# A change to a kernel

A Trainium2 kernel in Tile for eight cores. Each change is traced through the code before it is run; then its result is given, and at the end why.

## The inputs

From the reference program:

~~~python
kernel_name = 'mk_xattn_ffn_d1_seqx_r4_f50d2b'
~~~

The reference program's inputs, by name, type and shape, before any split over the cores:

~~~text
x: bfloat16 [8, 256, 512]
ctx_2048: bfloat16 [8, 256, 512]
mask_Bx1x2048_fk1: bfloat16 [8, 1, 512]
L0_xattn_Wq: bfloat16 [256, 256]
L0_xattn_bq: bfloat16 [256]
L0_xattn_Wk: bfloat16 [256, 256]
L0_xattn_bk: bfloat16 [256]
L0_xattn_Wv: bfloat16 [256, 256]
L0_xattn_bv: bfloat16 [256]
L0_ffn_gate_w: bfloat16 [8, 512]
L0_ffn_w1: bfloat16 [8, 704, 512]
L0_ffn_w2: bfloat16 [8, 512, 352]
~~~

## The kernel

This version passes the check below.

~~~python
from collections import deque
import numpy as np
import ml_dtypes
from concourse import bass, mybir
F32 = mybir.dt.float32
F32R = mybir.dt.float32r
BF = mybir.dt.bfloat16
I32 = mybir.dt.int32
AF = mybir.ActivationFunctionType
ALU = mybir.AluOpType
AX = mybir.AxisListType
NE = 8
CAP = 56
IOFF = (0, 128, 224)
def input_shard_spec():
    ax = ("core_a", "core_b", "hbm")
    return {"x": (ax, None, None), "ctx_2048": (ax, None, None), "mask_Bx1x2048_fk1": (ax, None, None)}
def kernel(tc, ins, outs):
    nc = tc.nc
    V, A, G, T = nc.vector, nc.scalar, nc.gpsimd, nc.tensor
    x, ctx, mask = ins["x"], ins["ctx_2048"], ins["mask_Bx1x2048_fk1"]
    Wq, Wk, Wv = ins["L0_xattn_Wq"], ins["L0_xattn_Wk"], ins["L0_xattn_Wv"]
    bq, bk, bv = ins["L0_xattn_bq"], ins["L0_xattn_bk"], ins["L0_xattn_bv"]
    gw, w1, w2 = ins["L0_ffn_gate_w"], ins["L0_ffn_w1"], ins["L0_ffn_w2"]
    out = outs[0]
    cst = np.zeros((128, 128 + 128 + CAP), np.float32)
    cst[:, 0:128] = np.eye(128)
    cst[:, 128:256] = np.triu(np.ones((128, 128)), 1)
    cst[:, 256:] = np.arange(1, CAP + 1)[None, :]
    cst_d = nc.inline_tensor(cst.astype(ml_dtypes.bfloat16), name="c_bf")
    cf = np.zeros((128, 140), np.float32)
    cf[:, 0:128] = np.eye(128)
    cf[:, 132:140] = np.arange(128)[:, None] // 16 == np.arange(8)[None, :]
    cf[:, 128:132] = (np.arange(128)[:, None] // 16) % 4 == np.arange(4)[None, :]
    cf_d = nc.inline_tensor(cf, name="c_f32")
    with (
        tc.sbuf_pool(name="const", bufs=1) as cp,
        tc.sbuf_pool(name="work", bufs=2) as wp,
        tc.sbuf_pool(name="ffn", bufs=3) as fp,
        tc.psum_pool(name="ps_av", bufs=1) as ps_av,
        tc.psum_pool(name="ps_m", bufs=1) as ps_m,
        tc.psum_pool(name="ps_gu", bufs=2) as ps_gu,
        tc.manual_schedule(engines={mybir.EngineType.PE, mybir.EngineType.Activation, mybir.EngineType.DVE, mybir.EngineType.Pool}),
    ):
        ep_open = tc.sbuf_pool(name="exp", bufs=14)
        ep = ep_open.__enter__()
        sc_open = tc.psum_pool(name="ps_sc", bufs=2)
        ps_sc = sc_open.__enter__()
        ps_l = None
        def ct(shape, dt, name):
            return cp.tile(shape, dt, name=name)
        cs = ct([128, 2, 512], BF, "cs")
        xs = ct([128, 2, 512], BF, "xs")
        nc.sync.dma_start(out=xs[:, 0, :], in_=x[0, 0:128, :])
        nc.scalar.dma_start(out=xs[:, 1, :], in_=x[0, 128:256, :])
        nc.scalar.dma_start(out=cs[:], in_=ctx[0].rearrange("(k p) t -> p k t", p=128))
        wT = {}
        for nm, w in (("k", Wk), ("q", Wq), ("v", Wv)):
            wT[nm] = ct([128, 2, 256], BF, "wT" + nm)
            nc.sync.dma_start_transpose(out=wT[nm][:], in_=w[:, :])
        junk = ct([128, 256], BF, "junk")
        V.memset(junk[:], 0.0)
        gws = ct([8, 512], BF, "gws")
        bb = ct([128, 2, 2], BF, "bb")
        mT = ct([128, 4], BF, "mT")
        cfs = ct([128, 140], F32, "cfs")
        with nc.allow_non_contiguous_dma("tiny"):
            nc.gpsimd.dma_start(out=bb[:, 1, :], in_=bk.rearrange("(k p) -> p k", p=128))
            nc.gpsimd.dma_start(out=bb[:, 0, :], in_=bq.rearrange("(k p) -> p k", p=128))
        nc.gpsimd.dma_start(out=cfs[:], in_=cf_d[:, :])
        with nc.allow_non_contiguous_dma("tiny"):
            nc.gpsimd.dma_start(out=mT[:], in_=mask[0].rearrange("o (k p) -> p (o k)", p=128))
        nc.scalar.dma_start(out=gws[:], in_=gw[:, :])
        ident32, hm, hm8 = cfs[:, 0:128], cfs[:, 128:132], cfs[:, 132:140]
        bvB = ct([128, 256], BF, "bvB")
        nc.gpsimd.dma_start(out=bvB[:], in_=bv.rearrange("(o c) -> o c", o=1).broadcast_to([128, 256]))
        cb = ct([128, 256 + CAP], BF, "cb")
        nc.gpsimd.dma_start(out=cb[:], in_=cst_d[:, :])
        ident, utri, iota1 = cb[:, 0:128], cb[:, 128:256], cb[:, 256 : 256 + CAP]
        ident32r = ct([128, 128], F32R, "ident32r")
        xT = ct([128, 4, 256], BF, "xT")
        nc.sync.dma_start_transpose(out=xT[:], in_=x[0])
        w1f = w1.rearrange("e o h -> (e o) h")
        w2f = w2.rearrange("e h i -> (e h) i")
        w1A = ct([128, 4, 4, 1408], BF, "w1A")
        w1P = [w1A[:, p] for p in range(4)]
        w2A = ct([128, 4, 3, 1024], BF, "w2A")
        w2P = [w2A[:, p] for p in range(4)]
        for p in range(4):
            nc.sync.dma_start_transpose(out=w1P[p], in_=w1f[1408 * p : 1408 * p + 1408, :])
            nc.sync.dma_start_transpose(out=w2P[p][:, 0:2, :], in_=w2f[1024 * p : 1024 * p + 1024, 0:256])
            nc.sync.dma_start_transpose(out=w2P[p][:, 2:3, :], in_=w2f[1024 * p : 1024 * p + 1024, 224:352])
        wps = ps_av.tile([128, 512], F32, name="wps", tag="av")
        for _ in range(18):
            T.matmul(wps[:, 0:256], lhsT=junk[:, 0:128], rhs=junk[:], start=True, stop=True)
        tw = ct([1, 1], F32, "tw")
        V.memset(tw[:], 1.0)
        tw2 = ct([1, 1], F32, "tw2")
        A.activation(out=tw2[:], in_=tw[:], func=AF.Exp)
        mhalf = ct([128, 2], F32, "mhalf")
        V.memset(mhalf[:], -0.5)
        vaug = ct([128, 4, 16, 32], BF, "vaug")
        V.memset(vaug[:, 0:2], 0.0)
        st = ct([128, 2, 6], F32, "st")
        mv = ct([128, 2, 2], F32, "mv")
        for k in range(2):
            V.bn_stats(out=st[:, k, :], in_=xs[:, k, :])
        for k in range(2):
            V.bn_aggr(out=mv[:, k, :], in_=st[:, k, :])
        rs = ct([128, 2], F32, "rs")
        V.tensor_scalar_add(out=rs[:], in0=mv[:, :, 1], scalar1=1e-5)
        G.tensor_tensor(out=rs[:], in0=rs[:], in1=mhalf[:], op=ALU.pow)
        G.memset(vaug[:, 2:4, :, 17:32], 0.0)
        xn = ct([128, 2, 512], BF, "xn")
        for k in range(2):
            V.tensor_scalar(out=xn[:, k, :], in0=xs[:, k, :], scalar1=mv[:, k, 0:1], scalar2=rs[:, k : k + 1],
                            op0=ALU.subtract, op1=ALU.mult)
        bcol = ct([128, 2, 2], F32, "bcol")
        V.tensor_copy(out=bcol[:], in_=bb[:])
        bm0 = ct([128, 1], F32, "bm0")
        V.tensor_tensor(out=bm0[:], in0=bcol[:, 0, 0:1], in1=hm[:, 0:1], op=ALU.mult)
        def pad_rows(p):
            G.memset(w2P[p][0:32, 2, :], 0.0)
        kT = [ct([128, 512], BF, f"kT{b}") for b in range(2)]
        qf = [None, ct([128, 512], BF, "qf")]
        qz = [[ct([128, 512], BF, f"qz{b}_{j}") for j in range(4)] for b in range(2)]
        qps = []
        def project(b, i):
            nm, src = (("q", xn), ("k", cs))[i]
            ps = ps_gu.tile([128, 512], F32, name="proj", tag="gu")
            for k in range(2):
                T.matmul(ps[:], lhsT=wT[nm][:, k, 128 * b : 128 * b + 128], rhs=src[:, k, :], start=(k == 0), stop=(k == 1))
            bc = bcol[:, i, b : b + 1]
            if i:
                if b == 0:
                    A.activation(out=kT[b][:], in_=ps[:], func=AF.Identity, bias=bc)
                else:
                    V.tensor_scalar_add(out=kT[b][:], in0=ps[:], scalar1=bc)
            elif b == 0:
                A.activation(out=qz[b][0][:, 0:256], in_=ps[:, 0:256], func=AF.Identity, bias=bm0[:], scale=hm[:, 0:1])
                V.tensor_scalar(out=qz[b][0][:, 256:], in0=ps[:, 256:], scalar1=bc, scalar2=hm[:, 0:1], op0=ALU.add, op1=ALU.mult)
                qps.append(ps)
            else:
                V.tensor_scalar_add(out=qf[b][:], in0=ps[:], scalar1=bc)
        def split_heads(b, j):
            if b:
                V.tensor_scalar(out=qz[b][j][:], in0=qf[b][:], scalar1=hm[:, j : j + 1], scalar2=None, op0=ALU.mult)
            else:
                V.tensor_scalar(out=qz[b][j][:], in0=qps[0][:], scalar1=bcol[:, 0, 0:1], scalar2=hm[:, j : j + 1], op0=ALU.add, op1=ALU.mult)
        project(0, 1)
        project(0, 0)
        wps2 = ps_m.tile([128, 512], F32, name="wps2", tag="m")
        for _ in range(10):
            T.matmul(wps2[:, 0:256], lhsT=junk[:, 0:128], rhs=junk[:], start=True, stop=True)
        split_heads(0, 1)
        mTf = ct([128, 4], F32, "mTf")
        V.tensor_copy(out=mTf[:], in_=mT[:])
        V.tensor_copy(out=ident32r[:], in_=ident32)
        bvm = ct([128, 4, 256], BF, "bvm")
        def make_v(s):
            ps = (ps_m, ps_gu)[s % 2].tile([128, 512], F32, name="vps", tag=("m", "gu")[s % 2])
            V.tensor_scalar(out=bvm[:, s, :], in0=bvB[:], scalar1=mTf[:, s : s + 1], scalar2=None, op0=ALU.mult)
            G.tensor_copy(out=vaug[:, s, :, 16:17], in_=mT[:, s : s + 1].unsqueeze(1).broadcast_to([128, 16, 1]))
            for k in range(2):
                T.matmul(ps[:, 0:256], lhsT=cs[:, k, 128 * s : 128 * s + 128], rhs=wT["v"][:, k, :], start=(k == 0), stop=(k == 1))
            V.scalar_tensor_tensor(out=vaug[:, s, :, 0:16], in0=ps[:, 0:256].rearrange("p (h d) -> p h d", d=16),
                                   scalar=mTf[:, s : s + 1],
                                   in1=bvm[:, s, :].rearrange("p (h d) -> p h d", d=16), op0=ALU.mult, op1=ALU.add)
        es = {}
        def score(k, pr):
            g, s = divmod(k, 4)
            b, j = g // 2, 2 * (g % 2) + pr
            sc = ps_sc.tile([128, 2, 512], F32, name="sc", tag="sc")
            for i in range(2):
                T.matmul(sc[:, i, :], lhsT=kT[b][64 * i : 64 * i + 64, 128 * s : 128 * s + 128],
                         rhs=qz[b][j][64 * i : 64 * i + 64, :], start=True, stop=True)
            e = ep.tile([128, 2, 512], BF, name="e", tag="e")
            A.activation(out=e[:], in_=sc[:], func=AF.Exp, scale=0.25)
            es[k, pr] = e
        xTr = ct([128, 4, 256], F32R, "xTr")
        at = [ct([128, 4, 128], F32R, f"at{p}") for p in range(2)]
        dens = ct([128, 4, 4, 4], F32, "dens")
        avs = {}
        def attend(k):
            g, s = divmod(k, 4)
            b, u = divmod(g, 2)
            if s == 0:
                avs[g] = ps_av.tile([128, 512], F32, name="av", tag="av")
            av = avs[g]
            for pr in range(2):
                for i in range(2):
                    o = 32 * (2 * i + pr)
                    T.matmul(av[o : o + 32, :], lhsT=vaug[:, s, 8 * b + 2 * u + pr + 4 * i, :], rhs=es[k, pr][:, i, :],
                             start=(s == 0), stop=(s == 3))
            if s == 3:
                ao = wp.tile([128, 512], F32R, name="ao")
                if calm[0]:
                    A.copy(out=ao[:, 0:256], in_=av[:, 0:256])
                    V.tensor_copy(out=ao[:, 256:], in_=av[:, 256:])
                else:
                    V.tensor_copy(out=ao[:], in_=av[:])
                avs[g] = ao
        def turn(g):
            b, u = divmod(g, 2)
            ao = avs[g]
            tp = ps_av.tile([128, 512], F32, name="tp", tag="av")
            for t in range(4):
                T.transpose(tp[:, 128 * t : 128 * t + 128].bitcast(F32R), ao[:, 128 * t : 128 * t + 128], ident32r[:])
            dn = dens[:, g]
            V.tensor_scalar_max(out=dn, in0=tp[:].rearrange("p (t j d) -> p t j d", t=4, j=4)[:, :, :, 16], scalar1=1e-30)
            rd = wp.tile([128, 4, 4], F32, name="rd")
            V.reciprocal(out=rd[:], in_=dn)
            V.tensor_tensor(out=rd[:], in0=rd[:], in1=mTf[:].unsqueeze(2).broadcast_to([128, 4, 4]), op=ALU.mult)
            tv = tp[:].rearrange("p (m r d) -> p m r d", m=8, r=2)[:, :, :, 0:16]
            own = at[b][:].rearrange("p t (i c) -> p (t i) c", i=2)[:, :, 32 * u : 32 * u + 32]
            V.tensor_tensor(out=own.rearrange("p m (r d) -> p m r d", r=2), in0=tv,
                            in1=rd[:].rearrange("p t (i r) -> p (t i) r", i=2).unsqueeze(3).broadcast_to([128, 8, 2, 16]), op=ALU.mult)
        gT = ct([128, 4, 8], F32R, "gT")
        gc = ct([8, 512], F32, "gc")
        def make_gate():
            G.tensor_copy(out=xTr[:], in_=xT[:])
            gst = ct([8, 6], F32, "gst")
            gmv = ct([8, 2], F32, "gmv")
            V.bn_stats(out=gst[:], in_=gws[:])
            V.bn_aggr(out=gmv[:], in_=gst[:])
            V.tensor_scalar(out=gc[:], in0=gws[:], scalar1=gmv[:, 0:1], scalar2=None, op0=ALU.subtract)
        def turn_gate():
            gps = ps_m.tile([128, 512], F32, name="gps", tag="m")
            for k in range(4):
                T.transpose(gps[:, 8 * k : 8 * k + 8], gc[:, 128 * k : 128 * k + 128], ident32[0:8, 0:8])
            V.tensor_copy(out=gT[:], in_=gps[:, 0:32].rearrange("p (k e) -> p k e", k=4))
        lgx = ct([128, 2, 8], F32, "lgx")
        def gate_x(p):
            ps = ps_gu.tile([128, 512], F32, name="lgx", tag="gu")
            for k in range(4):
                T.matmul(ps[:, 0:8], lhsT=xTr[:, k, 128 * p : 128 * p + 128], rhs=gT[:, k, :], start=(k == 0), stop=(k == 3))
            V.tensor_copy(out=lgx[:, p, :], in_=ps[:, 0:8])
        ovf = ct([128, 2, 8], BF, "ovf")
        ones = ct([128, 128], BF, "ones")
        G.memset(ones[:], 1.0)
        bad = ct([1, 16], F32, "bad")
        bads = ct([1, 8, 16], F32, "bads")
        alarm = ct([1, 1], I32, "alarm")
        NC = 80
        group = [list(range(8))]
        told = []
        def check():
            good = ct([128, NC], BF, "good")
            hi = ct([128, 64], BF, "hi")
            dn = dens[:].rearrange("p a b c -> p (a b c)")
            G.tensor_scalar(out=hi[:], in0=dn, scalar1=1e18, scalar2=None, op0=ALU.is_le)
            G.tensor_scalar(out=good[:, 0:64], in0=dn, scalar1=1e-18, scalar2=None, op0=ALU.is_ge)
            G.tensor_tensor(out=good[:, 0:64], in0=good[:, 0:64], in1=hi[:], op=ALU.mult)
            G.tensor_scalar(out=good[:, 64:80], in0=ovf[:].rearrange("p a e -> p (a e)"), scalar1=float(CAP), scalar2=None, op0=ALU.is_le)
            told.append(good)
        def tell():
            good = told.pop()
            tot = ps_av.tile([128, 512], F32, name="tot", tag="av")
            T.matmul(tot[:, 0:NC], lhsT=ones[:], rhs=good[:], start=True, stop=True)
            cnt = ct([1, 1], F32, "cnt")
            V.reduce_sum(out=cnt[:], in_=tot[0:1, 0:NC], axis=AX.X)
            V.tensor_scalar(out=bad[:], in0=cnt[:].broadcast_to([1, 16]), scalar1=128.0 * NC - 0.5, scalar2=None, op0=ALU.is_lt)
            told.append(tc.collective(replica_groups=group, shared_outs=[bads[:]], sems=1))
            cc = told[0].__enter__()
            told.append(cc)
            told.append(cc.remote_dma_broadcast_einops(bads[:], bad[:], remote_sem=cc.sems[0], repeat="R p f -> S p R f"))
        def heard():
            block, cc, inc = told
            cc.wait_inc(cc.sems[0], inc, acquire=[bads[:]])
            block.__exit__(None, None, None)
            V.reduce_max(out=alarm[:], in_=bads[:].rearrange("p r f -> p (r f)"), axis=AX.X)
        def alarm_flag():
            return nc.values_load(alarm[0:1, 0:1], min_val=0, max_val=1)
        every = [[ct([128, 8, 256], BF, f"every{p}{h}") for h in range(2)] for p in range(2)]
        def ship(p, h, zz):
            e = every[p][h]
            with tc.collective(replica_groups=group, shared_outs=[e[:]], sems=1) as cc:
                inc = cc.remote_dma_broadcast_einops(e[:], zz, remote_sem=cc.sems[0], repeat="R p f -> S p R f")
                cc.wait_inc(cc.sems[0], inc, acquire=[e[:]])
            nc.sync.dma_start(out=out[:, 128 * p : 128 * p + 128, 256 * h : 256 * h + 256].rearrange("r p f -> p r f"), in_=e[:])
        def redo(flag):
            ep_open.__exit__(None, None, None)
            rp_open = tc.sbuf_pool(name="redo", bufs=1)
            rp = rp_open.__enter__()
            def rt(shape, dt, name):
                return rp.tile(shape, dt, name=name)
            with tc.If(flag > 0):
                mk = rt([128, 512], F32, "mk")
                off = rt([128, 512], F32, "off")
                mps = ps_l.tile([128, 512], F32, name="mps", tag="l")
                for c in range(4):
                    T.matmul(mps[:, 128 * c : 128 * c + 128], lhsT=mT[:, c : c + 1].broadcast_to([128, 128]), rhs=ident, start=True, stop=True)
                V.tensor_copy(out=mk[:], in_=mps[:])
                V.tensor_scalar(out=off[:], in0=mk[:], scalar1=-1.0, scalar2=1e6, op0=ALU.add, op1=ALU.mult)
                atf = rt([128, 2, 4, 128], F32R, "atf")
                qs = rt([128, 2, 512], BF, "qs")
                ks = rt([128, 2, 512], BF, "ks")
                for b in range(2):
                    V.tensor_copy(out=ks[:, b, :], in_=kT[b][:])
                    V.tensor_copy(out=qs[:, b, :], in_=qz[b][0][:])
                    for j in range(1, 4):
                        V.tensor_tensor(out=qs[:, b, :], in0=qs[:, b, :], in1=qz[b][j][:], op=ALU.add)
                with tc.For_i(0, 2) as b:
                    with tc.For_i(0, 8) as h:
                        qh = rp.tile([128, 512], BF, name="qh")
                        V.tensor_scalar(out=qh[:], in0=qs[:, bass.ds(b, 1), :].rearrange("p o t -> p (o t)"),
                                        scalar1=hm8[:, bass.ds(h, 1)], scalar2=None, op0=ALU.mult)
                        for t in range(4):
                            ss = ps_l.tile([128, 512], F32, name="ss", tag="l")
                            T.matmul(ss[:], lhsT=qh[:, 128 * t : 128 * t + 128], rhs=ks[:, bass.ds(b, 1), :].rearrange("p o t -> p (o t)"),
                                     start=True, stop=True)
                            d = rp.tile([128, 512], F32, name="d")
                            V.scalar_tensor_tensor(out=d[:], in0=ss[:], scalar=0.25, in1=mk[:], op0=ALU.mult, op1=ALU.mult)
                            V.tensor_tensor(out=d[:], in0=d[:], in1=off[:], op=ALU.add)
                            top = rp.tile([128, 1], F32, name="top")
                            V.reduce_max(out=top[:], in_=d[:], axis=AX.X)
                            V.tensor_scalar(out=top[:], in0=top[:], scalar1=-1.0, scalar2=None, op0=ALU.mult)
                            ex = rp.tile([128, 512], BF, name="ex")
                            A.activation(out=ex[:], in_=d[:], func=AF.Exp, bias=top[:])
                            ept = ps_l.tile([128, 512], F32, name="ept", tag="l")[:, :].bitcast(BF)
                            for c in range(4):
                                T.transpose(ept[:, 128 * c : 128 * c + 128], ex[:, 128 * c : 128 * c + 128], ident)
                            exT = rp.tile([128, 4, 128], BF, name="exT")
                            V.tensor_copy(out=exT[:], in_=ept[:, 0:512].rearrange("p (c t) -> p c t", c=4))
                            avf = ps_l.tile([128, 512], F32, name="avf", tag="l")
                            for c in range(4):
                                T.matmul(avf[:, 0:32], lhsT=exT[:, c, :], rhs=vaug[:, c, bass.ds(8 * b + h, 1), :].rearrange("p o d -> p (o d)"),
                                         start=(c == 0), stop=(c == 3))
                            rf = rp.tile([128, 1], F32, name="rf")
                            V.tensor_scalar_max(out=rf[:], in0=avf[:, 16:17], scalar1=1e-30)
                            V.reciprocal(out=rf[:], in_=rf[:])
                            V.tensor_scalar(out=atf[:, bass.ds(b, 1), t, bass.ds(16 * h, 16)].rearrange("p o d -> p (o d)"), in0=avf[:, 0:16],
                                            scalar1=rf[:], scalar2=mTf[:, t : t + 1], op0=ALU.mult, op1=ALU.mult)
                zf = rt([128, 2, 512], F32, "zf")
                cwf = rt([128, 2, 8], F32, "cwf")
                xbT = rt([128, 2, 4, 128], BF, "xbT")
                for p in range(2):
                    lf = ps_l.tile([128, 512], F32, name="lf", tag="l")
                    yf = ps_l.tile([128, 512], F32, name="yf", tag="l")
                    for k in range(4):
                        T.matmul(lf[:, 0:8], lhsT=xTr[:, k, 128 * p : 128 * p + 128], rhs=gT[:, k, :], start=(k == 0), stop=False)
                    for k in range(4):
                        T.matmul(lf[:, 0:8], lhsT=atf[:, p, k, :], rhs=gT[:, k, :], start=False, stop=(k == 3))
                    for k in range(4):
                        T.transpose(yf[:, 128 * k : 128 * k + 128].bitcast(F32R), atf[:, p, k, :], ident32r[:])
                    lgf = rp.tile([128, 8], F32, name="lgf")
                    V.tensor_copy(out=lgf[:], in_=lf[:, 0:8])
                    mf = rp.tile([128, 8], F32, name="mf")
                    V.max(out=mf[:], in_=lgf[:])
                    sf = rp.tile([128, 8], F32, name="sf")
                    V.tensor_scalar(out=sf[:], in0=lgf[:], scalar1=mf[:, 1:2], scalar2=None, op0=ALU.is_ge)
                    V.tensor_tensor(out=zf[:, p, :], in0=yf[:], in1=xs[:, p, :], op=ALU.add)
                    bsf = rp.tile([128, 6], F32, name="bsf")
                    bmf = rp.tile([128, 2], F32, name="bmf")
                    V.bn_stats(out=bsf[:], in_=zf[:, p, :])
                    V.bn_aggr(out=bmf[:], in_=bsf[:])
                    r = rp.tile([128, 1], F32, name="rsf")
                    V.tensor_scalar_add(out=r[:], in0=bmf[:, 1:2], scalar1=1e-5)
                    G.tensor_tensor(out=r[:], in0=r[:], in1=mhalf[:, 0:1], op=ALU.pow)
                    nf = rp.tile([128, 1], F32, name="nf")
                    V.tensor_scalar(out=nf[:], in0=mf[:, 0:1], scalar1=r[:], scalar2=-1.0, op0=ALU.mult, op1=ALU.mult)
                    cf_ = cwf[:, p, :]
                    A.activation(out=cf_, in_=lgf[:], func=AF.Exp, bias=nf[:], scale=r[:])
                    V.tensor_tensor(out=cf_, in0=cf_, in1=sf[:], op=ALU.mult)
                    uf = rp.tile([128, 1], F32, name="uf")
                    V.reduce_sum(out=uf[:], in_=cf_, axis=AX.X)
                    V.reciprocal(out=uf[:], in_=uf[:])
                    V.tensor_scalar(out=cf_, in0=cf_, scalar1=uf[:], scalar2=0.5, op0=ALU.mult, op1=ALU.mult)
                    xf = rp.tile([128, 512], BF, name="xf")
                    V.tensor_scalar(out=xf[:], in0=zf[:, p, :], scalar1=bmf[:, 0:1], scalar2=r[:], op0=ALU.subtract, op1=ALU.mult)
                    xp = ps_l.tile([128, 512], F32, name="xp", tag="l")[:, :].bitcast(BF)
                    for k in range(4):
                        T.transpose(xp[:, 128 * k : 128 * k + 128], xf[:, 128 * k : 128 * k + 128], ident)
                    V.tensor_copy(out=xbT[:, p], in_=xp[:, 0:512].rearrange("p (k t) -> p k t", k=4))
                with tc.For_i(0, 4) as q:
                    with tc.For_i(0, 2) as p:
                        with tc.For_i(0, 2) as ee:
                            gf = [ps_l.tile([128, 512], F32, name=f"gf{h}", tag="l") for h in range(2)]
                            for h in range(2):
                                for k in range(4):
                                    T.matmul(gf[h][:, 0:352], lhsT=xbT[:, bass.ds(p, 1), k, :].rearrange("p o t -> p (o t)"),
                                             rhs=w1A[:, bass.ds(q, 1), k, bass.ds(704 * ee + 352 * h, 352)].rearrange("p o t -> p (o t)"), start=(k == 0), stop=(k == 3))
                            tf = rp.tile([128, 352], F32, name="tf")
                            A.activation(out=tf[:], in_=gf[0][:, 0:352], func=AF.Tanh, scale=0.5)
                            V.scalar_tensor_tensor(out=tf[:], in0=tf[:], scalar=1.0, in1=gf[0][:, 0:352], op0=ALU.add, op1=ALU.mult)
                            af = rp.tile([128, 352], BF, name="af")
                            V.tensor_tensor(out=af[:], in0=tf[:], in1=gf[1][:, 0:352], op=ALU.mult)
                            ap = ps_l.tile([128, 512], F32, name="ap", tag="l")[:, :].bitcast(BF)
                            for i in range(3):
                                T.transpose(ap[:, 128 * i : 128 * i + 128], af[:, IOFF[i] : IOFF[i] + 128], ident)
                            aT = rp.tile([128, 3, 128], BF, name="aT")
                            V.tensor_copy(out=aT[:], in_=ap[:, 0:384].rearrange("p (i t) -> p i t", i=3))
                            yq = ps_l.tile([128, 512], F32, name="yq", tag="l")
                            for i in range(3):
                                T.matmul(yq[:], lhsT=aT[:, i, :], rhs=w2A[:, bass.ds(q, 1), i, bass.ds(512 * ee, 512)].rearrange("p o t -> p (o t)"), start=(i == 0), stop=(i == 2))
                            zs = zf[:, bass.ds(p, 1), :].rearrange("p o t -> p (o t)")
                            V.scalar_tensor_tensor(out=zs, in0=yq[:], scalar=cwf[:, bass.ds(p, 1), bass.ds(ee + 2 * q, 1)].rearrange("p o t -> p (o t)"),
                                                   in1=zs, op0=ALU.mult, op1=ALU.add)
                zb = rt([128, 2, 512], BF, "zb")
                V.tensor_copy(out=zb[:], in_=zf[:])
                for p in range(2):
                    for h in range(2):
                        ship(p, h, zb[:, p, 256 * h : 256 * h + 256])
            rp_open.__exit__(None, None, None)
        later = []
        flag = []
        calm = [False]
        def settle():
            todo = later[:]
            later.clear()
            for f in todo:
                f()
        def ffn(p):
            late = p == 1
            cyc = [0]
            def bank(name):
                if not late:
                    return ps_m.tile([128, 512], F32, name=name, tag="m")[:, :]
                if name not in ("yp", "op", "tps"):
                    return ps_l.tile([128, 512], F32, name=name, tag="l")[:, :]
                cyc[0] += 1
                if cyc[0] % 2:
                    return ps_av.tile([128, 512], F32, name=name, tag="av")[:, :]
                return ps_m.tile([128, 512], F32, name=name, tag="m")[:, :]
            def gu_bank():
                if late:
                    return ps_l.tile([128, 2, 256], F32, name="gu2", tag="l")[:, :, :]
                cyc[0] += 1
                if calm[0] and cyc[0] % 3 == 0:
                    return ps_l.tile([128, 2, 256], F32, name="gu2", tag="l")[:, :, :]
                return ps_gu.tile([128, 2, 256], F32, name="gu", tag="gu")[:, :, :]
            small = bank if late else (lambda name: ps_gu.tile([128, 512], F32, name=name, tag="gu")[:, :])
            yps = bank("yps")
            T.matmul(yps, lhsT=ident, rhs=xs[:, p, :], start=True, stop=False)
            lps = small("lps")
            for k in range(4):
                T.matmul(lps[:, 0:8], lhsT=at[p][:, k, :], rhs=gT[:, k, :], start=(k == 0), stop=(k == 3))
            for k in range(4):
                T.matmul(yps[:, 128 * k : 128 * k + 128], lhsT=at[p][:, k, :], rhs=ident32r[:], start=False, stop=(k == 3))
            lg = wp.tile([128, 8], F32, name="lg")
            V.tensor_tensor(out=lg[:], in0=lps[:, 0:8], in1=lgx[:, p, :], op=ALU.add)
            mx = wp.tile([128, 8], F32, name="mx")
            V.max(out=mx[:], in_=lg[:])
            sel = wp.tile([128, 8], BF, name="sel")
            V.tensor_scalar(out=sel[:], in0=lg[:], scalar1=mx[:, 1:2], scalar2=None, op0=ALU.is_ge)
            bst = wp.tile([128, 6], F32, name="bst")
            bmv = wp.tile([128, 2], F32, name="bmv")
            V.bn_stats(out=bst[:], in_=yps)
            V.bn_aggr(out=bmv[:], in_=bst[:])
            r = wp.tile([128, 1], F32, name="r")
            V.tensor_scalar_add(out=r[:], in0=bmv[:, 1:2], scalar1=1e-5)
            G.tensor_tensor(out=r[:], in0=r[:], in1=mhalf[:, 0:1], op=ALU.pow)
            y1 = wp.tile([128, 512], F32, name="y1")
            (A.copy if late else V.tensor_copy)(out=y1[:], in_=yps)
            yield 0.7, 0.9
            cps = small("cum")
            T.matmul(cps[:, 0:8], lhsT=utri, rhs=sel[:], start=True, stop=True)
            posm = ovf[:, p, :]
            V.scalar_tensor_tensor(out=posm, in0=cps[:, 0:8], scalar=1.0, in1=sel[:], op0=ALU.add, op1=ALU.mult)
            P = wp.tile([128, 8, CAP], BF, name="P")
            def place(a, b):
                V.tensor_tensor(out=P[:, a:b, :], in0=iota1.unsqueeze(1).broadcast_to([128, b - a, CAP]),
                                in1=posm[:, a:b].unsqueeze(2).broadcast_to([128, b - a, CAP]), op=ALU.is_equal)
            place(0, 2)
            xb = wp.tile([128, 512], BF, name="xb")
            if late:
                nb = wp.tile([128, 1], F32, name="nb")
                V.tensor_scalar(out=nb[:], in0=bmv[:, 0:1], scalar1=r[:], scalar2=-1.0, op0=ALU.mult, op1=ALU.mult)
                A.activation(out=xb[:], in_=y1[:], func=AF.Identity, bias=nb[:], scale=r[:])
            else:
                V.tensor_scalar(out=xb[:], in0=y1[:], scalar1=bmv[:, 0:1], scalar2=r[:], op0=ALU.subtract, op1=ALU.mult)
            place(2, 8)
            nm = wp.tile([128, 1], F32, name="nm")
            V.tensor_scalar(out=nm[:], in0=mx[:, 0:1], scalar1=r[:], scalar2=-1.0, op0=ALU.mult, op1=ALU.mult)
            yield 0.1, 1.7
            xds = {}
            def dispatch(q):
                dps = bank("dps") if late or calm[0] or q != 1 else small("dps")
                for k in range(4):
                    T.matmul(dps[:, 2 * CAP * k : 2 * CAP * (k + 1)], lhsT=xb[:, 128 * k : 128 * k + 128],
                             rhs=P[:, 2 * q : 2 * q + 2, :].rearrange("p e c -> p (e c)"), start=True, stop=True)
                xd = fp.tile([128, 4, 2 * CAP], BF, name=f"xd{p}", bufs=4)
                src = dps[:, 0 : 8 * CAP].rearrange("p (k c) -> p k c", k=4)
                if calm[0]:
                    A.activation(out=xd[:], in_=src, func=AF.Copy)
                else:
                    V.tensor_copy(out=xd[:], in_=src)
                xds[q] = xd
            acs = {}
            def up(e):
                w, xd, c0 = w1P[e // 2], xds[e // 2], CAP * (e % 2)
                gu = gu_bank()
                th = fp.tile([128, 3 * CAP], F32, name=f"th{p}")
                def evac():
                    A.activation(out=th[:], in_=gu[:, 0, 0 : 3 * CAP], func=AF.Tanh, scale=0.5)
                    a1 = fp.tile([128, 3 * CAP], F32, name=f"a1{p}")
                    V.scalar_tensor_tensor(out=a1[:], in0=th[:], scalar=1.0, in1=gu[:, 0, 0 : 3 * CAP], op0=ALU.add, op1=ALU.mult)
                    ac = fp.tile([128, 3 * CAP], BF, name=f"ac{p}", bufs=5)
                    V.tensor_tensor(out=ac[:], in0=a1[:], in1=gu[:, 1, 0 : 3 * CAP], op=ALU.mult)
                    acs[e] = ac
                for half in range(2):
                    for i in range(3):
                        o = 704 * (e % 2) + 352 * half + IOFF[i]
                        for k in range(4):
                            T.matmul(gu[:, half, CAP * i : CAP * i + CAP], lhsT=w[:, k, o : o + 128], rhs=xd[:, k, c0 : c0 + CAP],
                                     start=(k == 0), stop=(k == 3))
                        if i == 2 and half:
                            later.append(evac)
                        yield 0.13, 0.0
            ysb = wp.tile([128, 4, 512], BF, name="ysb")
            def down(q):
                yp = bank("yp")
                for i in range(3):
                    for ee in range(2):
                        m = 64 if i < 2 else CAP
                        T.matmul(yp[64 * ee : 64 * ee + m, :], lhsT=acs[2 * q + ee][:, CAP * i : CAP * i + m],
                                 rhs=w2P[q][:, i, 512 * ee : 512 * ee + 512], start=(i == 0), stop=(i == 2))
                if late and q == 3:
                    A.activation(out=ysb[:, q, 0:256], in_=yp[:, 0:256], func=AF.Copy)
                    V.tensor_copy(out=ysb[:, q, 256:512], in_=yp[:, 256:512])
                elif calm[0]:
                    A.activation(out=ysb[:, q, :], in_=yp, func=AF.Copy)
                else:
                    V.tensor_copy(out=ysb[:, q, :], in_=yp)
            def weights():
                pe = wp.tile([128, 8], F32, name="pe")
                A.activation(out=pe[:], in_=lg[:], func=AF.Exp, bias=nm[:], scale=r[:])
                V.tensor_tensor(out=pe[:], in0=pe[:], in1=sel[:], op=ALU.mult)
                sm = wp.tile([128, 1], F32, name="sm")
                V.reduce_sum(out=sm[:], in_=pe[:], axis=AX.X)
                V.reciprocal(out=sm[:], in_=sm[:])
                cw = wp.tile([128, 8], BF, name="cw")
                V.tensor_scalar(out=cw[:], in0=pe[:], scalar1=sm[:], scalar2=0.5, op0=ALU.mult, op1=ALU.mult)
                G.memset(Pw[:, :, CAP:64], 0.0)
                G.tensor_tensor(out=Pw[:, :, 0:CAP], in0=P[:], in1=cw[:].unsqueeze(2).broadcast_to([128, 8, CAP]), op=ALU.mult)
            Pw = wp.tile([128, 8, 64], BF, name="Pw")
            Pc = wp.tile([128, 4, 128], BF, name="Pc")
            dispatch(0)
            yield 0.27, 0.0
            dispatch(1)
            yield 0.27, 0.7
            for q in range(4):
                if not late:
                    pad_rows(q)
                yield from up(2 * q)
                if q >= 2:
                    settle()
                    down(q - 2)
                    yield 0.9, 0.0
                yield from up(2 * q + 1)
                if q + 2 < 4:
                    dispatch(q + 2)
                    yield 0.27, 0.0
                if q == 0:
                    later.append(weights)
                if q == 2:
                    tpb = bank("tps").bitcast(BF)
                    for qq in range(4):
                        T.transpose(tpb[:, 128 * qq : 128 * qq + 128], Pw[:, 2 * qq : 2 * qq + 2, :].rearrange("p e c -> p (e c)"), ident)
                    (A.copy if calm[0] else V.tensor_copy)(out=Pc[:], in_=tpb[:, 0:512].rearrange("p (q c) -> p q c", q=4))
                    yield 0.3, 0.0
            settle()
            down(2)
            yield 0.9, 0.4
            z = wp.tile([128, 2, 256], BF, name="z")
            parts = 2 if late else 1
            w = 512 // parts
            ops = [bank("op") if not late else ps_l.tile([128, 512], F32, name="op", tag="l")[:, :] for _ in range(parts)]
            def combine(h, qs):
                for q in qs:
                    T.matmul(ops[h][:, 0:w], lhsT=Pc[:, q, :], rhs=ysb[:, q, w * h : w * h + w], start=(q == 0), stop=(q == 3))
            if late:
                for h in range(parts):
                    combine(h, (0, 1))
            settle()
            down(3)
            yield 0.9, 0.8
            for h in range(parts):
                combine(h, (2, 3) if late else range(4))
                V.tensor_tensor(out=z[:].rearrange("p a b -> p (a b)")[:, w * h : w * h + w], in0=ops[h][:, 0:w],
                                in1=y1[:, w * h : w * h + w], op=ALU.add)
            ev = every[p]
            if p == 0:
                heard()
            else:
                flag.append(alarm_flag())
            with tc.collective(replica_groups=group, shared_outs=[e[:] for e in ev], sems=2) as cc:
                incs = [cc.remote_dma_broadcast_einops(ev[h][:], z[:, h, :], remote_sem=cc.sems[h], repeat="R p f -> S p R f")
                        for h in range(2)]
                for h in range(2):
                    cc.wait_inc(cc.sems[h], incs[h], acquire=[ev[h][:]])
                    nc.sync.dma_start(out=out[:, 128 * p : 128 * p + 128, 256 * h : 256 * h + 256].rearrange("r p f -> p r f"), in_=ev[h][:])
        urgent = deque()
        fillers = deque()
        for s in range(4):
            fillers.append((s, 0.45, lambda s=s: make_v(s)))
        fillers.append((5, 0.5, lambda: project(1, 1)))
        fillers.append((6, 0.5, lambda: project(1, 0)))
        fillers.append((8, 0.0, make_gate))
        fillers.append((11, 0.3, turn_gate))
        fillers.append((13, 0.5, lambda: gate_x(0)))
        fillers.append((14, 0.5, lambda: gate_x(1)))
        splits = {5: (0, 2), 6: (0, 3), 9: (1, 0), 10: (1, 1), 11: (1, 2), 12: (1, 3)}
        for k in range(0, 16, 2):
            n = 2 * k + 5
            if k < 14:
                urgent.append((n, 0.7, lambda k=k: (attend(k), attend(k + 1))))
            else:
                urgent.append((31, 0.4, lambda: attend(14)))
                urgent.append((33, 0.4, lambda: attend(15)))
            if k % 4 == 2:
                urgent.append((n + 2, 0.3, lambda k=k: turn(k // 4)))
        genA = ffn(0)
        alive = True
        ready, chain = 21, 2
        def step(gen):
            nonlocal alive
            try:
                return next(gen)
            except StopIteration:
                alive = False
                return 0.0, 0.0
        for n in range(32):
            settle()
            score(n // 2, n % 2)
            if n in splits:
                split_heads(*splits[n])
            budget = 0.45 if n < 24 else 0.62
            if chain and alive and n >= ready:
                c, l = step(genA)
                budget -= c
                ready = n + max(1, int(l / 0.9 + 0.99))
                chain -= 1
            while urgent and urgent[0][0] <= n:
                _, c, f = urgent.popleft()
                f()
                budget -= c
            while fillers and fillers[0][0] <= n and budget > 0.1:
                _, c, f = fillers.popleft()
                f()
                budget -= c
            while alive and budget > 0.06 and n >= ready:
                c, l = step(genA)
                budget -= c
                if l:
                    ready = n + max(1, int(l / 0.9 + 0.99))
        calm[0] = True
        sc_open.__exit__(None, None, None)
        l_open = tc.psum_pool(name="ps_l", bufs=4)
        ps_l = l_open.__enter__()
        clock, ready_a = 0.0, 0.0
        gen_b, ready_b, chain_b = ffn(1), 0.0, True
        waits = 0
        checked = None
        while alive or gen_b is not None or urgent:
            settle()
            if checked is not None and clock > checked + 1.5:
                tell()
                checked = None
            if urgent and waits <= 0:
                _, c, f = urgent.popleft()
                f()
                clock += c
                waits, ready_b = (1.0, clock + 1.8) if not urgent else (0.9, 0.0)
                waits_end = clock + waits
                continue
            if urgent and clock >= waits_end:
                waits = 0
                continue
            b_ok = not urgent and gen_b is not None and ready_b <= clock
            a_ok = alive and ready_a <= clock
            if b_ok and (chain_b or not a_ok):
                try:
                    c, l = next(gen_b)
                    clock += c
                    ready_b = clock + l
                    if l == 0.7:
                        chain_b = False
                        check()
                        checked = clock
                except StopIteration:
                    gen_b = None
            elif a_ok:
                c, l = step(genA)
                clock += c
                ready_a = clock + l
            else:
                clock += 0.1
        redo(flag[0])
        l_open.__exit__(None, None, None)
~~~

## The check

Each version is built for the chip and then run in the instruction-level simulator with its race detector on. The run must end, and the outputs must be finite and agree with the reference within bounds. A version can fail by a data race, a semaphore race, a deadlock, NaN or inf, wrong values, a read of memory that it has not written, or a refusal by the build. The simulator fills memory that was never written with NaN and refuses most reads of bytes that still belong to an earlier tile. Tile gives a tile its slot at its first write; tiles of one tag take their slots in the order in which the code first writes them, while other ready work may be reordered; a deadlock over slots is found when the kernel is built.

## Change 1, to the kernel above

~~~diff
--- before.py
+++ after.py
@@ -495,7 +495,7 @@
                     A.activation(out=th[:], in_=gu[:, 0, 0 : 3 * CAP], func=AF.Tanh, scale=0.5)
                     a1 = fp.tile([128, 3 * CAP], F32, name=f"a1{p}")
                     V.scalar_tensor_tensor(out=a1[:], in0=th[:], scalar=1.0, in1=gu[:, 0, 0 : 3 * CAP], op0=ALU.add, op1=ALU.mult)
-                    ac = fp.tile([128, 3 * CAP], BF, name=f"ac{p}", bufs=5)
+                    ac = fp.tile([128, 3 * CAP], BF, name=f"ac{p}", bufs=8 if late else 5)
                     V.tensor_tensor(out=ac[:], in0=a1[:], in1=gu[:, 1, 0 : 3 * CAP], op=ALU.mult)
                     acs[e] = ac
                 for half in range(2):
@@ -508,20 +508,18 @@
                             later.append(evac)
                         yield 0.13, 0.0
             ysb = wp.tile([128, 4, 512], BF, name="ysb")
-            def down(q):
-                yp = bank("yp")
+            def down(q, h0=0, h1=2, name="yp"):
+                a, b = 256 * h0, 256 * h1
+                yp = bank(name)
                 for i in range(3):
                     for ee in range(2):
                         m = 64 if i < 2 else CAP
-                        T.matmul(yp[64 * ee : 64 * ee + m, :], lhsT=acs[2 * q + ee][:, CAP * i : CAP * i + m],
-                                 rhs=w2P[q][:, i, 512 * ee : 512 * ee + 512], start=(i == 0), stop=(i == 2))
-                if late and q == 3:
-                    A.activation(out=ysb[:, q, 0:256], in_=yp[:, 0:256], func=AF.Copy)
-                    V.tensor_copy(out=ysb[:, q, 256:512], in_=yp[:, 256:512])
-                elif calm[0]:
-                    A.activation(out=ysb[:, q, :], in_=yp, func=AF.Copy)
+                        T.matmul(yp[64 * ee : 64 * ee + m, a:b], lhsT=acs[2 * q + ee][:, CAP * i : CAP * i + m],
+                                 rhs=w2P[q][:, i, 512 * ee + a : 512 * ee + b], start=(i == 0), stop=(i == 2))
+                if calm[0]:
+                    A.activation(out=ysb[:, q, a:b], in_=yp[:, a:b], func=AF.Copy)
                 else:
-                    V.tensor_copy(out=ysb[:, q, :], in_=yp)
+                    V.tensor_copy(out=ysb[:, q, a:b], in_=yp[:, a:b])
             def weights():
                 pe = wp.tile([128, 8], F32, name="pe")
                 A.activation(out=pe[:], in_=lg[:], func=AF.Exp, bias=nm[:], scale=r[:])
@@ -545,8 +543,8 @@
                 yield from up(2 * q)
                 if q >= 2:
                     settle()
-                    down(q - 2)
-                    yield 0.9, 0.0
+                    down(q - 2, 0, 1 if late else 2)
+                    yield 0.45 if late else 0.9, 0.0
                 yield from up(2 * q + 1)
                 if q + 2 < 4:
                     dispatch(q + 2)
@@ -560,36 +558,49 @@
                     (A.copy if calm[0] else V.tensor_copy)(out=Pc[:], in_=tpb[:, 0:512].rearrange("p (q c) -> p q c", q=4))
                     yield 0.3, 0.0
             settle()
-            down(2)
-            yield 0.9, 0.4
-            z = wp.tile([128, 2, 256], BF, name="z")
-            parts = 2 if late else 1
-            w = 512 // parts
-            ops = [bank("op") if not late else ps_l.tile([128, 512], F32, name="op", tag="l")[:, :] for _ in range(parts)]
-            def combine(h, qs):
+            down(2, 0, 1 if late else 2)
+            yield 0.45 if late else 0.9, 0.4
+            z = wp.tile([128, 512], BF, name="z")
+            ev = every[p]
+            def combine(op, a, b, qs):
                 for q in qs:
-                    T.matmul(ops[h][:, 0:w], lhsT=Pc[:, q, :], rhs=ysb[:, q, w * h : w * h + w], start=(q == 0), stop=(q == 3))
-            if late:
-                for h in range(parts):
-                    combine(h, (0, 1))
+                    T.matmul(op[:, 0 : b - a], lhsT=Pc[:, q, :], rhs=ysb[:, q, a:b], start=(q == 0), stop=(q == 3))
+            def finish(op, a, b):
+                V.tensor_tensor(out=z[:, a:b], in0=op[:, 0 : b - a], in1=y1[:, a:b], op=ALU.add)
+            def send(cc, h):
+                return cc.remote_dma_broadcast_einops(ev[h][:], z[:, 256 * h : 256 * h + 256], remote_sem=cc.sems[h], repeat="R p f -> S p R f")
+            def store(cc, h, inc):
+                cc.wait_inc(cc.sems[h], inc, acquire=[ev[h][:]])
+                nc.sync.dma_start(out=out[:, 128 * p : 128 * p + 128, 256 * h : 256 * h + 256].rearrange("r p f -> p r f"), in_=ev[h][:])
             settle()
-            down(3)
-            yield 0.9, 0.8
-            for h in range(parts):
-                combine(h, (2, 3) if late else range(4))
-                V.tensor_tensor(out=z[:].rearrange("p a b -> p (a b)")[:, w * h : w * h + w], in0=ops[h][:, 0:w],
-                                in1=y1[:, w * h : w * h + w], op=ALU.add)
-            ev = every[p]
-            if p == 0:
+            if not late:
+                down(3)
+                yield 0.9, 0.8
+                op = bank("op")
+                combine(op, 0, 512, range(4))
+                finish(op, 0, 512)
                 heard()
+                with tc.collective(replica_groups=group, shared_outs=[e[:] for e in ev], sems=2) as cc:
+                    incs = [send(cc, h) for h in range(2)]
+                    for h in range(2):
+                        store(cc, h, incs[h])
             else:
-                flag.append(alarm_flag())
-            with tc.collective(replica_groups=group, shared_outs=[e[:] for e in ev], sems=2) as cc:
-                incs = [cc.remote_dma_broadcast_einops(ev[h][:], z[:, h, :], remote_sem=cc.sems[h], repeat="R p f -> S p R f")
-                        for h in range(2)]
-                for h in range(2):
-                    cc.wait_inc(cc.sems[h], incs[h], acquire=[ev[h][:]])
-                    nc.sync.dma_start(out=out[:, 128 * p : 128 * p + 128, 256 * h : 256 * h + 256].rearrange("r p f -> p r f"), in_=ev[h][:])
+                with tc.collective(replica_groups=group, shared_outs=[e[:] for e in ev], sems=2) as cc:
+                    down(3, 0, 1)
+                    op = [ps_l.tile([128, 512], F32, name="op", tag="l")[:, :] for _ in range(2)]
+                    combine(op[0], 0, 256, (0, 1))
+                    down(0, 1, 2)
+                    combine(op[0], 0, 256, (2, 3))
+                    finish(op[0], 0, 256)
+                    incs = [send(cc, 0)]
+                    for q in range(1, 4):
+                        down(q, 1, 2)
+                    combine(op[1], 256, 512, range(4))
+                    finish(op[1], 256, 512)
+                    incs.append(send(cc, 1))
+                    flag.append(alarm_flag())
+                    for h in range(2):
+                        store(cc, h, incs[h])
         urgent = deque()
         fillers = deque()
         for s in range(4):
~~~

### Trace

1. The diff, in order.
   - `ac` gets `bufs=8 if late else 5`: tag `ac1` grows from 5 to 8 slots of 168 BF values (336 bytes).
   - `down` takes `h0, h1, name` and works on columns `a:b` of `yp`, `w2P` and `ysb`. The split evacuation for `q == 3` goes.
   - The three `down` calls inside the loop and after it do only columns 0:256 when late, and yield 0.45 instead of 0.9.
   - `z` becomes `[128, 512]`. `combine`, `finish`, `send` and `store` replace inline code.
   - The first page-half (`p == 0`) takes `op` after its last yield. The late one opens the collective first, then runs `down(3, 0, 1)`, the second halves, two sends, `alarm_flag()` and the stores.

2. SBUF space. With 32-byte rounding, const is 130816 bytes: 69632 in `w1A` and `w2A`, 16384 in `every`, 8192 in `qz`, and the rest small. `work` is 2 × 13600 = 27200. `ffn` is 7168 (`xd`) + 8064 (`th`, `a1`) + 13 × 352 = 4576 (`ac`), giving 19808. These sum to 177824. `exp` adds 14 × 2048 = 28672, giving 206496. After `ep_open.__exit__` the `redo` pool takes its place with about 29888 bytes, giving 207712. The Trainium skill gives about 208 KiB usable. Both fit, with about 5100 bytes left in the worse case, and the change added only 1056.

3. Do the late second halves find their `ac` tiles alive? `down(0, 1, 2)` runs after `up(7)` and reads `acs[0]` and `acs[1]`. The late generator writes eight `ac1` tiles, e = 0..7, one per `evac`. With 8 slots no tile needs another's slot, so holding `acs[0]` until the end blocks no writer. The first generator keeps 5 under tag `ac0`, and its `down` calls cover both halves at the old places. Closed by `bufs=8 if late else 5`.

4. Is every `acs[e]` created before use? `evac` sets `acs[e]` when `later` is settled. The `settle()` before `down(3, 0, 1)` comes after `up(7)` appended its `evac`, and the main loop settles before each step as well. `acs[6]` and `acs[7]` exist.

5. Coverage of `ysb` in the late pass. At q = 2, `down(0, 0, 1)` writes `ysb[:, 0, 0:256]`; at q = 3, row 1; after the loop, row 2; then `down(3, 0, 1)` writes row 3. `combine(op[0], 0, 256, (0, 1))` and `(2, 3)` read exactly these. The second halves are row 0 by `down(0, 1, 2)` and rows 1 to 3 by `for q in range(1, 4)`, before `combine(op[1], 256, 512, range(4))`. Every column is written once before its read. On partitions, ee = 0 covers 0–63 and ee = 1 covers 64–127, so all 128 rows are filled at i = 0.

6. Accumulation in `yp`. For `a, b = 256, 512` the matmul has `yp[64 * ee : 64 * ee + m, 256:512]` and `w2P[q][:, i, 512 * ee + 256 : 512 * ee + 512]`, both 256 wide, matching the activation that reads `yp[:, a:b]`. The i = 0 matmul of ee = 0 clears bits on quadrants 0 and 1; that of ee = 1 clears quadrants 2 and 3. The skill's PSUM page puts the zero region at bank × written quadrants, so neither clears the other. At i = 2, 56 rows are added, still within their own quadrants. The unwritten half of each fresh bank is never read.

7. Does a `down` placed between the two parts of `combine(op[0])` clear its sum? `op[0]` lies in a `ps_l` bank. `bank("yp")` for late alternates `ps_av` and `ps_m`. By count: `down(0)` gets av, `tps` gets m, `down(1)` av, `down(2)` m, `down(3)` av, then `down(0, 1, 2)` m, and av, m, av for the rest. Live tiles occupy different banks, so q = 2 adds onto the sum of q = 0 and 1. `op[1]` starts with `start=(q == 0)` in its own bank.

8. Slot cycles. `ps_av` and `ps_m` have one slot each. Each `yp` is read by one activation right after its six matmuls, so a slot's release needs only earlier program lines. PE, ACT, DVE and Pool keep program order under `manual_schedule`. PE waits on ACT for `ysb`, and ACT waits on PE for an earlier `yp`; the arrows all point backward. `ps_l` has 4 slots, while only two `op` tiles outlive the consumed `gu` tiles. For p = 0, `bank("op")` is first written after `down(3)` evacuates, as needed with one `ps_m` slot.

9. Could the smaller yields let the late generator end first, reading `alarm` before `heard()` writes it, or finding `told` short? After the yield with l = 0.7 sets `chain_b = False`, the first generator is taken whenever `a_ok`. Its remaining waits are about 0.4 and 0.8. In 1.2 units at 0.13 the late one makes about 9 `up` steps; its first changed yield needs 30 (`up(0)` to `up(4)`). So the first generator ends before any changed cost is reached, and the schedule up to `heard()` is the same. `alarm` is written in an earlier trace position than `alarm_flag()`.

10. `z` halves. `send(cc, 0)` reads `z[:, 0:256]`, and `finish(op[1], 256, 512)` writes columns 256:512, disjoint bytes. Even if tracked as one tile, the write would wait for a DMA whose peers only need to have entered their collective, which happens on each core before any of this work. `z[:, 256 * h : 256 * h + 256]` has the `[128, 256]` shape of the former `z[:, h, :]`.

11. Compute inside the collective. `tell` opens a collective that stays open across ordinary steps until `heard`, so the printed code already places engine work in such a block. The first generator's collective closes with no yield inside, and the late block has none either, so they do not nest. `ev` for p = 1 has no earlier reader or writer, so opening it earlier exposes no live bytes. Each of `sems[0]` and `sems[1]` gets one broadcast and one `wait_inc` with its own `inc`. Each store follows its wait with `acquire=[ev[h][:]]`.

12. `alarm_flag()` now sits after both sends and before the waits. It depends on `reduce_max` in `heard`, whose wait needs nothing from this block. Whether `values_load` has special terms inside a collective is not in the printed lines.

13. Operand legality: `finish` has one PSUM input and an SBUF one; ACT evacuations read PSUM and write BF to SBUF; the widths agree. The names `parts`, `w` and `ops` have no remaining outer use.

14. Weighing: no fault found. The riskiest new access is the late re-read of `acs[0]` by `down(0, 1, 2)`, closed by the eight `ac1` slots. The remaining doubt is the register load and compute inside the collective block. The forecast is a pass.

Verdict before the run: it passes the check (chance of passing: 83 in 100).

### Result

The version passed the check.

## Why change 1 passed

A near version deadlocked:

~~~text
concourse.bass_interp.DeadlockException: Deadlock detected!
Tile ac1_1273 (needed by I-1274, InstTensorTensor from kernel.py::499) is waiting for a slot of tag 'ac1' (without tag= or offset=, a tile's tag is its name) of pool 'ffn' (bufs=5); all of that tag's slots are held by ac1_1070, ac1_1117, ac1_1165, ac1_1196, ac1_1234.
If the tiles on a line above must be live at the same time, raise bufs= for their tag or give some of them another tag.
Core 0, ins I-1309, InstTensorScalarPtr from kernel.py::497 deadlocked waiting for instruction I-1274, InstTensorTensor from kernel.py::499 to start in instruction I-1309
[cut]
~~~

From that version to this one:

~~~diff
--- before.py
+++ after.py
@@ -496,5 +496,5 @@
                     a1 = fp.tile([128, 3 * CAP], F32, name=f"a1{p}")
                     V.scalar_tensor_tensor(out=a1[:], in0=th[:], scalar=1.0, in1=gu[:, 0, 0 : 3 * CAP], op0=ALU.add, op1=ALU.mult)
-                    ac = fp.tile([128, 3 * CAP], BF, name=f"ac{p}", bufs=5)
+                    ac = fp.tile([128, 3 * CAP], BF, name=f"ac{p}", bufs=8 if late else 5)
                     V.tensor_tensor(out=ac[:], in0=a1[:], in1=gu[:, 1, 0 : 3 * CAP], op=ALU.mult)
                     acs[e] = ac
~~~

The change makes the late `down` calls in the loop do only columns 0:256. The second halves come after `up(7)`, so `acs[0]`, first read by `down(0, 0, 1)`, is read again by `down(0, 1, 2)`. All eight `ac1` tiles then have to live at once. `bufs=8 if late else 5` gives each its own slot.

The near version differs only there, with `bufs=5`. Its message shows five holders, `ac1_1070` to `ac1_1234`, and `ac1_1273` waiting. By write order these are likely e = 0 to 4, and e = 5. The sixth tile needs the slot of `acs[0]`, which is freed only after `down(0, 1, 2)`. On PE that follows `down(2, 0, 1)`, which reads `acs[5]`, the very tile that cannot be written: a cycle. I-1309, the message says, waits for I-1274 to start. Likely it is the first DVE operation of the next `evac` (its `scalar_tensor_tensor`, after the Tanh on ACT), held behind I-1274 in DVE order.

That the tiles of one tag share its slots, and that all five were held, comes from the message; that a tile keeps its slot until its last reader is done is how Tile releases tiles. Before the change, `down(0)` read `acs[0]` and `acs[1]` whole before `up(5)`, so five slots sufficed.

The chip side of the pass is not run.

The trace in hindsight. The forecast was right, and step 3 decided it: "With 8 slots no tile needs another's slot". The near version's message bears this out.

Step 1 is loose in one word: `combine` was already a function before the change, so it replaces no inline code and only takes new arguments.

Step 9 undercounts: "In 1.2 units at 0.13 the late one makes about 9" treats two waits as one. Each rounds up: 4 steps for 0.4 and 7 for 0.8, up to 11. That is still below 30, so its conclusion stands.

The recounted sums in step 2 hold: 177824, 206496, 207712, and 1056 added bytes. The bank order in step 7 also holds.

Step 10's remark on when peers enter is a guess, and step 12 leaves open whether `values_load` has special terms inside a collective. The pass settles the second for the checker, not the first: computing, `alarm_flag()` and the `z` halves inside the collective are accepted.

To carry over. When part of a tile's reading is moved behind later writes of the same tag, count the tiles alive up to the last moved reader and compare with `bufs=`. Check too whether that reader follows, on its engine, one that needs the blocked tile.
